# A change to a kernel

A Trainium2 kernel in Tile. Each change is traced through the code before it is run; then its result is given, and at the end why.

## The inputs

From the reference program:

~~~python
kernel_name = 'mk_adj_seq_d4_adj_128_1134f4'
~~~

The reference program's inputs, by name, type and shape:

~~~text
x: float32 [8, 2048, 128]
adj: int32 [2048, 2048]
L0_gnn_Wq: float32 [128, 128]
L0_gnn_Wk: float32 [128, 128]
L0_gnn_Wv: float32 [128, 128]
L0_gnn_Wo: float32 [128, 128]
L0_gnn_bo: float32 [128]
L0_gnn_ln1_g: float32 [128]
L0_gnn_ln1_b: float32 [128]
L0_gnn_W1: float32 [128, 256]
L0_gnn_b1: float32 [256]
L0_gnn_W2: float32 [256, 128]
L0_gnn_b2: float32 [128]
L0_gnn_ln2_g: float32 [128]
L0_gnn_ln2_b: float32 [128]
L1_gnn_Wq: float32 [128, 128]
L1_gnn_Wk: float32 [128, 128]
L1_gnn_Wv: float32 [128, 128]
L1_gnn_Wo: float32 [128, 128]
L1_gnn_bo: float32 [128]
L1_gnn_ln1_g: float32 [128]
L1_gnn_ln1_b: float32 [128]
L1_gnn_W1: float32 [128, 256]
L1_gnn_b1: float32 [256]
L1_gnn_W2: float32 [256, 128]
L1_gnn_b2: float32 [128]
L1_gnn_ln2_g: float32 [128]
L1_gnn_ln2_b: float32 [128]
L2_gnn_W: float32 [128, 128]
L2_gnn_a_src: float32 [128]
L2_gnn_a_dst: float32 [128]
L2_gnn_ln_gamma: float32 [128]
L2_gnn_ln_beta: float32 [128]
L3_gnn_W: float32 [128, 128]
L3_gnn_a_src: float32 [128]
L3_gnn_a_dst: float32 [128]
L3_gnn_ln_gamma: float32 [128]
L3_gnn_ln_beta: float32 [128]
~~~

## The kernel

This version passes the check below. Parts that the changes do not touch are left out, as marked.

~~~python
from contextlib import ExitStack
import concourse.bass as bass
import concourse.tile as tile
from concourse import mybir
from concourse.masks import make_identity
from concourse._compat import with_exitstack
F32 = mybir.dt.float32
F16 = mybir.dt.float16
BF16 = mybir.dt.bfloat16
FP8 = mybir.dt.float8e4
I32 = mybir.dt.int32
AF = mybir.ActivationFunctionType
ALU = mybir.AluOpType
AX = mybir.AxisListType
P = 128
B, N, D = 8, 2048, 128
NT = N // P
NH = 8
HD = 16
FF = 256
NEG = -1e30
CLAMP = 1e29
EPS = 1e-5
SLOPE = 0.2
NB = 8
CHUNK = 4 * NB * (D + 2)
KVB = 6
SCALED = 2
BASE, MANY, FOLD = 28, 16, 2
CAPS = [BASE + FOLD, 23, 21, 20, 19, 18, 18, 17, 16, 16, 15, 14, 14, 13, 12, 11]
EARLY = (((8, 3), (12, 2), (16, 1)), ((8, 3), (12, 1)))
ORDER = {2: ((0, 0, 12), (1, 0, 8), (0, 12, 16), (1, 8, 12)),
         4: ((0, 0, 8), (1, 0, 8), (0, 8, 16), (1, 8, 12))}
SEG = 128
BINS = 64
SUM_MIN, SUM_MAX = 1e-25, 1e30
SCORE_MAX = 80.0
def split(s, n):
    k = -(-s // n)
    return [s // k + (i < s % k) for i in range(k)]
def cut(k, end, n):
    res = []
    for m in split(end - k, n):
        res.append((k, m, False))
        k += m
    return res
def pieces(l, n):
    done, res = [0] * NT, []
    if l > 0:
        for t, k, end in ORDER[n]:
            res += [(t, *c) for c in cut(k, end, n)]
            done[t] = end
    for t in range(NT):
        chunks = cut(done[t], CAPS[t] if t > 0 else BASE, n)
        if t == 0:
            chunks.insert(l == 0, (BASE, FOLD, True))
        res += [(t, *c) for c in chunks]
    return res
@with_exitstack
def sparse_path(ctx: ExitStack, tc: tile.TileContext, ins: dict, out: bass.AP, flag: bass.AP):
    nc = tc.nc
    const = ctx.enter_context(tc.tile_pool(name="const", bufs=1))
    work = ctx.enter_context(tc.tile_pool(name="work", bufs=2))
    small = ctx.enter_context(tc.tile_pool(name="small", bufs=2))
    dram = ctx.enter_context(tc.tile_pool(name="dram", bufs=1, space=bass.MemoryType.DRAM))
    pacc = ctx.enter_context(tc.tile_pool(name="pacc", bufs=2, space=bass.MemoryType.PSUM))
    pw = ctx.enter_context(tc.tile_pool(name="pw", bufs=1, space=bass.MemoryType.PSUM))
    pm = ctx.enter_context(tc.tile_pool(name="pm", bufs=3, space=bass.MemoryType.PSUM))
    def misc():
        return pm.tile([P, 512], F32, tag="m", name="m")
    ident = const.tile([P, P], F32, name="ident")
    make_identity(nc, ident)
    ident_bf = const.tile([P, P], BF16, name="ident_bf")
    nc.vector.tensor_copy(ident_bf, ident)
    ones_bf = const.tile([P, P], BF16, name="ones_bf")
    nc.vector.memset(ones_bf, 1.0)
    center = const.tile([P, P], F32, name="center")
    nc.vector.tensor_scalar_add(center, ident, -1.0 / P)
    onesc = const.tile([P, 1], F32, name="onesc")
    nc.vector.memset(onesc, 1.0)
    half = const.tile([P, 8], F32, name="half")
    nc.vector.memset(half, -0.5)
    spread = const.tile([P, P], F32, name="spread")
# ... lines 84 to 87 left out
    merge = const.tile([P, P], F32, name="merge")
# ... lines 89 to 92 left out
    group = const.tile([P, P // MANY], F32, name="group")
# ... lines 94 to 96 left out
    eps = const.tile([P, 1], F32, name="eps")
    nc.vector.memset(eps, (EPS / D) ** 0.5)
    iota1 = const.tile([P, N], F16, name="iota1")
    nc.gpsimd.iota(iota1, [[1, N]], base=1, channel_multiplier=0, allow_small_or_imprecise_dtypes=True)
    node = const.tile([P, NT], F32, name="node")
    nc.gpsimd.iota(node, [[P, NT]], base=0, channel_multiplier=1, allow_small_or_imprecise_dtypes=True)
    bufs = [const.tile([P, CHUNK], F32, name=f"kv{i}") for i in range(KVB)]
    turn = [-1]
    def buffer():
        turn[0] += 1
        return bufs[turn[0] % KVB]
    kept = [dram.tile([P, B * P], F32, name=f"kept{t}") for t in range(NT)]
    perm = const.tile([P, NT], I32, name="perm")
    lists = const.tile([P, sum(CAPS)], I32, name="lists")
    lmask = const.tile([P, sum(CAPS)], F32, name="lmask")
    first = [sum(CAPS[:t]) for t in range(NT)]
    sorted_lists = const.tile([P, BASE + CAPS[1]], I32, name="sorted_lists")
    ranks = dram.tile([N, 1], F32, name="ranks")
    own = const.tile([P, NT, B], F32, name="own")
    score = const.tile([P, 2, NT, 2 * B], F32, name="score")
    over = const.tile([P, 2, NT], F32, name="over")
    found = dram.tile([N, N // SEG * 8], F32, name="found")
    dmin = const.tile([P, 4, NT], F32, name="dmin")
    dmax = const.tile([P, 4, NT], F32, name="dmax")
    pair = pw.tile([P, 512], F32, name="pair")
    def load(name, shape, src=None):
        t = const.tile(shape, F32, name=f"w_{name}")
        nc.scalar.dma_start(t, ins[name] if src is None else src)
        return t
    spare = [0, work.tile([P, NB * 2 * D], F32, tag="rows", name="spare", bufs=1)]
    def line(n):
        if spare[0] + n > NB * 2 * D:
            spare[:] = [0, work.tile([P, 2, 4, P], F32, tag="hT", name="spare1", bufs=1)]
            spare[1] = spare[1].rearrange("p f b c -> p (f b c)")
        spare[0] += n
        return spare[1][:1, spare[0] - n : spare[0]]
    def row(name, n):
        t = line(n)
        nc.scalar.dma_start(t, ins[name].rearrange("p a b -> p (a b)") if n > D else ins[name])
        return t
    W = {}
# ... lines 138 to 147 left out
    for l in (2, 3):
        W[l] = {
            "h": const.tile([P, D + 2], F32, name=f"w_L{l}_h"),
# ... lines 151 to 155 left out
    last_g = const.tile([P, D], F32, name="last_g")
    last_b = const.tile([P, D], F32, name="last_b")
# ... lines 158 to 161 left out
    def parts(row, k):
        n = row.shape[-1]
        t = const.tile([P, n], BF16, name=f"parts_{k}")
        nc.vector.memset(t, 0.0)
        for i in range(3):
            h = part.bitcast(BF16)[:, :n]
            nc.vector.tensor_copy(h, row)
            nc.vector.tensor_copy(t[32 * i : 32 * i + 1, :], h)
            if i < 2:
                nc.vector.tensor_sub(row, row, h)
        return t
    def fold(w, gain, offset_col, columns):
        pr = pair
        nc.tensor.matmul(pr[:1, :columns], offset_col, w[:, :columns], start=True, stop=True)
        yield
        r = line(columns)
        nc.vector.tensor_copy(r, pr[:1, :columns])
        nc.vector.tensor_scalar_mul(w[:, :columns], w[:, :columns], gain)
        return r
    def centered(w):
        m = small.tile([P, 1], F32, tag="mean", name="mean")
        m = m[: w.shape[0], :]
        nc.vector.tensor_reduce(m, w, axis=AX.X, op=ALU.add)
        nc.vector.tensor_scalar_mul(m, m, -1.0 / D)
        nc.vector.tensor_scalar_add(w, w, m)
    def residual(gain, k):
        t = const.tile([P, P], F32, name=f"res_{k}")
        nc.vector.tensor_scalar_mul(t, center, gain)
        return t
# ... lines 191 to 236 left out
    def width(l):
        return NB * (2 * D if l < 2 else D + 2)
    tables = [dram.tile([N + (l > 1), width(l)], F32, name=f"table{l}") for l in range(4)]
    x_rows = ins["x_nodes"]
    def state_tile():
        return work.tile([P, B, P], F32, tag="xT", name="xT", bufs=3)
    def load_state(t):
        xT = state_tile()
        nc.sync.dma_start(xT.rearrange("p b n -> p (b n)"), kept[t])
        return xT
    def gather(l, index, dst):
        nc.gpsimd.indirect_dma_start(
            out=dst, out_offset=None, in_=tables[l][:, :],
            in_offset=bass.IndirectOffsetOnAxis(ap=index, axis=0),
            bounds_check=N - (l < 2), oob_is_err=False,
        )
    def transpose4(src):
        pt = misc()
        for j in range(4):
            nc.tensor.transpose(pt[:, j * P : (j + 1) * P], src[:, j, :], ident)
        return pt.rearrange("p (b c) -> p b c", c=P)
    def fetch_state(t, box):
        x = work.tile([P, B, D], F32, tag="xn", name="xs", bufs=1)
# ... lines 260 to 264 left out
        for _ in range(3):
# ... lines 266 to 272 left out
    def find_lists(t):
        every = work.tile([P, N // SEG * 8], F32, tag="cand", name="cand", bufs=3)
# ... lines 275 to 278 left out
        for _ in range(12):
            yield
        s = CAPS[t] if t > 0 else BASE + FOLD * (P // MANY)
        rounds = s // 8 + 1
        top = small.tile([P, 48], F32, tag="top", name="top")
        for r in range(rounds):
            nc.vector.max(top[:, 8 * r : 8 * r + 8], every)
            if r + 1 < rounds:
                nc.vector.match_replace(every, top[:, 8 * r : 8 * r + 8], every, 0.0)
# ... lines 288 to 290 left out
        if t == 0:
            few = small.tile([P, 1], F32, tag="few", name="few", bufs=1)
            nc.vector.tensor_single_scalar(few, node[:, 0:1], float(MANY), op=ALU.is_ge)
            nc.vector.scalar_tensor_tensor(
                over[:, 1, 0:1], top[:, BASE : BASE + 1], few, over[:, 1, 0:1],
                op0=ALU.mult, op1=ALU.max,
            )
            pf = misc()[:, : s - BASE]
            nc.tensor.matmul(pf, spread, top[:, BASE:s], start=True, stop=True)
            own = small.tile([P, P // MANY, FOLD], F32, tag="own", name="own", bufs=1)
# ... lines 301 to 303 left out
            )
            s = CAPS[0]
            nc.vector.tensor_reduce(
                top[:, BASE:s], own.rearrange("p g i -> p i g"), axis=AX.X, op=ALU.add
# ... lines 308 to 310 left out
        far = small.tile([P, 48], F32, tag="far", name="far")
# ... lines 312 to 318 left out
    def order_lists(t):
        n = (BASE, CAPS[1])[t]
        mine = lists[:, first[t] : first[t] + n]
        place = small.tile([P, BASE], F32, tag="place", name="place", bufs=1)
# ... lines 323 to 331 left out
        for _ in range(6):
            yield
        key = small.tile([P, 32], F32, tag="key", name="key", bufs=1)
# ... lines 335 to 339 left out
        top = small.tile([P, 48], F32, tag="top", name="top")
        for r in range(0, n, 8):
            nc.vector.max(top[:, r : r + 8], key)
            if r + 8 < n:
                nc.vector.match_replace(key, top[:, r : r + 8], key, 0.0)
        yield
        for i, b in EARLY[t]:
            late = small.tile([P, 1], F32, tag="late", name="late", bufs=1)
# ... lines 348 to 350 left out
            nc.vector.scalar_tensor_tensor(
                over[:, 1, t : t + 1], top[:, i - 1 : i], late, over[:, 1, t : t + 1],
                op0=ALU.mult, op1=ALU.max,
            )
        to = sorted_lists[:, t * BASE : t * BASE + n]
# ... lines 356 to 359 left out
    def folded_sums(w, box):
        columns = w.shape[-1]
        ps = misc()[:, :columns]
        for i in range(FOLD):
            nc.tensor.matmul(ps, merge, w[:, i, :], start=i == 0, stop=i == FOLD - 1)
        box["folded"] = small.tile([P, columns], F32, tag="folded", name="folded", bufs=1)
        nc.scalar.copy(box["folded"], ps)
    def reciprocal_sums(l, t, w, columns, folded):
        sums = small.tile([P, columns], F32, tag="sums", name="sums")
        n = CAPS[t] if t > 0 else BASE
        if l < 2:
            while n > 2:
# ... lines 372 to 379 left out
        if t == 0:
            nc.vector.tensor_add(sums, sums, folded)
        nc.vector.tensor_reduce(dmin[:, l, t : t + 1], sums, axis=AX.X, op=ALU.min)
        nc.vector.tensor_reduce(dmax[:, l, t : t + 1], sums, axis=AX.X, op=ALU.max)
        nc.vector.reciprocal(sums, sums)
        return sums
    def normed(z, dst):
        yield
        ss = small.tile([P, 4], F32, tag="ss", name="ss", bufs=3)
# ... lines 389 to 393 left out
        rs = small.tile([P, 4], F32, tag="rs", name="rs", bufs=3)
# ... lines 395 to 400 left out
    def clear_late():
        rows = rows_of(blocks[0][0])
        nc.vector.memset(rows, 0.0)
        for l in (1, 2, 3):
            for t in range(NT - 3, NT):
                for _ in range(3):
                    yield
                put_rows(l, t, rows)
    def put_rows(l, t, rows):
        nc.gpsimd.indirect_dma_start(
            out=tables[l][:, :],
            out_offset=bass.IndirectOffsetOnAxis(ap=perm[:, t : t + 1], axis=0),
            in_=rows[:, : width(l)], in_offset=None,
        )
    def project(l, i, xT, rows, t):
        w = W[l]
        if l < 2:
            for h in range(0, 4, 2):
# ... lines 419 to 424 left out
                for j in range(2):
                    nc.tensor.matmul(
                        pp[:, j, :], xT[:, i + h + j, :], w["qkv"][:, D:],
                        start=w["bias"] is None and j == 0, stop=True, skip_group_check=True,
                    )
                yield
# ... lines 431 to 460 left out
    def state_done(l, t, box):
        box["halves"] = box.get("halves", 0) + 1
        if box["halves"] == 2:
            if l < 3:
                nc.sync.dma_start(kept[t], box["x"].rearrange("p b n -> p (b n)"))
                put_rows(l + 1, t, box["rows"])
                put[l + 1] += 1
            state(l, t + 3)
    def attention_begin(l, t, box):
# ... lines 470 to 472 left out
        xT = box["x"]
        if t == 0:
            kind = dict(tag="q") if l == 0 else dict(tag="xn", bufs=1)
            qf = work.tile([P, NB, D], F32, name="qf", **kind)
        box["q"] = q = work.tile([P, NB, D], F32, tag="q", name="q")
        for i in range(0, NB, 4):
# ... lines 479 to 484 left out
            for j in range(4):
                nc.tensor.matmul(
                    pq[:, j, :], xT[:, i + j, :], wt["qkv"][:, :D],
                    start=wt["bias"] is None and j == 0, stop=True, skip_group_check=True,
                )
            yield
# ... lines 491 to 503 left out
    def attention_chunk(l, c):
        box, t, k, ns = c["box"], c["t"], c["k"], c["ns"]
        if k == 0:
            box["acc"] = pacc.tile([P, NB // 4, 512], F32, tag="acc", name="acc")
            box["w"] = work.tile([P, max(CAPS), NB * NH], F32, tag="w", name="w")
        acc, w, q = box["acc"], box["w"], box["qf" if c["folded"] else "q"]
        kv = c["buf"].rearrange("p s (b c) -> p s b c", b=NB)
        kk = kv[:, :, :, :D]
        nc.vector.tensor_mul(kk, kk, q[:, None].to_broadcast([P, ns, NB, D]))
        yield
        sc = small.tile([P, 2, NB * NH], F32, tag="sc", name="sc", bufs=3)
        nc.vector.tensor_reduce(
            sc[:, :ns].rearrange("p s (b h) -> p (s b) h", h=NH),
            kk.rearrange("p s b (h j) -> p (s b) h j", h=NH), axis=AX.X, op=ALU.add,
        )
        for i in range(ns):
            at = first[t] + k + i
            nc.scalar.activation(
                w[:, k + i, :], sc[:, i], AF.Exp, bias=lmask[:, at : at + 1], scale=1.0
            )
        yield
        vv = kv[:, :, :, D:].rearrange("p s b (j h) -> p (s b) j h", h=NH)
        nc.vector.tensor_mul(
            vv, vv,
            w[:, k : k + ns, :].rearrange("p s (b h) -> p (s b) h", h=NH)[:, :, None, :]
            .to_broadcast([P, ns * NB, HD, NH]),
        )
        yield
        if c["folded"]:
            folded_sums(w[:, BASE:, :], box)
        for i in range(ns):
            for j in range(NB // 4):
                nc.tensor.matmul(
                    acc[:, j, :], merge if c["folded"] else ident, kv[:, i, 4 * j : 4 * j + 4, D:],
                    start=k + i == 0, stop=c["last"] and i == ns - 1,
                )
            yield
    def sums(l, t, box):
        box["r"] = reciprocal_sums(l, t, box["w"], NB * (NH if l < 2 else 1), box.get("folded"))
    def outputs(l, t, box):
        r, acc = box["r"], box["acc"]
        box["o"] = o = work.tile([P, NB, D], F32, tag="o", name="o", bufs=1)
        if l < 2:
            nc.vector.tensor_mul(
                o.rearrange("p b (j h) -> p b j h", h=NH),
                acc.rearrange("p a (b j h) -> p (a b) j h", j=HD, h=NH),
                r.rearrange("p (b h) -> p b h", h=NH)[:, :, None, :].to_broadcast([P, NB, HD, NH]),
            )
        else:
            nc.vector.tensor_mul(
                o, acc.rearrange("p a (b c) -> p (a b) c", c=D),
                r[:, :, None].to_broadcast([P, NB, D]),
            )
    def rows_of(box):
        if "rows" not in box:
            box["rows"] = work.tile([P, NB * 2 * D], F32, tag="rows", name="rows", bufs=1)
        return box["rows"]
    def attention_tail(l, t, box, i):
        wt = W[l]
        xT = box["x"]
        oT = work.tile([P, 4, P], F32, tag="oT", name="oT")
# ... lines 565 to 577 left out
            )
            nc.tensor.matmul(
                z[:, j, :], oT[:, j, :], wt["o"], start=False, stop=True, skip_group_check=True
            )
        n1 = work.tile([P, 4, D], F32, tag="n", name="n1")
        yield from normed(z, n1)
        n1T = work.tile([P, 4, P], F32, tag="nT", name="n1T")
        pt = transpose4(n1)
        yield
        nc.scalar.copy(n1T, pt)
        yield
        hT = work.tile([P, 2, 4, P], F32, tag="hT", name="hT", bufs=1)
        for f in range(2):
            ph = misc()
            nc.tensor.matmul(
                ph, wt["1"][:, f * P : (f + 1) * P], n1T.rearrange("p b c -> p (b c)"),
                start=True, stop=True,
            )
            yield
            nc.scalar.activation(
                hT[:, f].rearrange("p b c -> p (b c)"), ph, AF.Relu,
                bias=wt["col"][:, 4 + f : 5 + f], scale=1.0,
            )
        yield
        y = misc().rearrange("p (b c) -> p b c", c=D)
        nc.tensor.matmul(
            y, ones_bf, wt["row_y"][:, None, :].to_broadcast([P, 4, D]),
            start=True, stop=False, skip_group_check=True,
        )
        for j in range(4):
            nc.tensor.matmul(
                y[:, j, :], n1T[:, j, :], wt["res2"], start=False, stop=False,
                skip_group_check=True,
            )
            for f in range(2):
                nc.tensor.matmul(
                    y[:, j, :], hT[:, f, j, :], wt["2"][:, f, :], start=False, stop=f == 1,
                    skip_group_check=True,
                )
        n2 = work.tile([P, 4, D], F32, tag="n", name="n2")
        yield from normed(y, n2)
        pt = transpose4(n2)
        yield
        nc.scalar.copy(xT[:, i : i + 4, :], pt)
        yield
        yield from project(l + 1, i, xT, rows_of(box), t)
        yield
        state_done(l, t, box)
    def gat_chunk(l, c):
        box, t, k, ns = c["box"], c["t"], c["k"], c["ns"]
        mine = own[:, t, :]
        if c["folded"]:
            pf = misc()[:, :NB]
            nc.tensor.matmul(pf, spread, mine, start=True, stop=True)
            mine = small.tile([P, NB], F32, tag="mine", name="mine", bufs=1)
            nc.scalar.copy(mine, pf)
            yield
        if k == 0:
            box["acc"] = pacc.tile([P, NB // 4, 512], F32, tag="acc", name="acc")
            at, n = (0 if t % 2 == 0 else 512 - NB * CAPS[t]), CAPS[t]
            box["w"] = pair[:, at : at + NB * n].rearrange("p (s b) -> p s b", b=NB)
        acc, w = box["acc"], box["w"]
        hs = c["buf"]
        wc = w[:, k : k + ns, :]
        wa, wb = hs[:, :, NB * D : NB * (D + 1)], hs[:, :, NB * (D + 1) :]
        nc.vector.tensor_mul(wb, wb, mine[:, None, :].to_broadcast([P, ns, NB]))
        nc.vector.tensor_max(wc, wa, wb)
        if c["folded"]:
            box["wf"] = small.tile([P, FOLD, NB], F32, tag="wf", name="wf", bufs=1)
            nc.vector.tensor_max(box["wf"], wa, wb)
        ws = small.tile([P, 4, SCALED], F32, tag="ws", name="ws", bufs=3)
        nc.vector.tensor_max(
            ws[:, :ns, :], wa[:, :, NB - SCALED :], wb[:, :, NB - SCALED :]
        )
        yield
        hv = hs[:, :, : NB * D].rearrange("p s (b c) -> p s b c", b=NB)
        nv = NB - SCALED
        nc.vector.tensor_mul(
            hv[:, :, :nv, :], hv[:, :, :nv, :], wc[:, :, :nv, None].to_broadcast([P, ns, nv, D])
        )
        for i in range(ns):
            for b in range(nv, NB):
                nc.scalar.mul(hv[:, i, b, :], hv[:, i, b, :], ws[:, i, b - nv : b - nv + 1])
        yield
        left = -(-ns // 2)
        if ns > 1:
            nc.vector.tensor_add(hv[:, : ns - left], hv[:, : ns - left], hv[:, left:ns])
        yield
        if c["folded"]:
            folded_sums(box["wf"], box)
        for i in range(left):
            for j in range(NB // 4):
                nc.tensor.matmul(
                    acc[:, j, :], merge if c["folded"] else ident, hv[:, i, 4 * j : 4 * j + 4, :],
                    start=k + i == 0, stop=c["last"] and i == left - 1,
                )
        yield
    def gat_tail(l, t, box):
        wt = W[l]
        xT = box["x"]
        if l == 2:
            ns = [work.tile([P, 4, D], F32, tag="n", name="n2") for _ in range(2)]
        else:
            n = rows_of(box)[:, : B * D].rearrange("p (b d) -> p b d", d=D)
            ns = [n[:, :4, :], n[:, 4:, :]]
        ys = [None, None]
        ss = small.tile([P, 8], F32, tag="ss", name="ss", bufs=3)
        rs = small.tile([P, 8], F32, tag="rs", name="rs", bufs=3)
        def added(h):
            ys[h] = y = misc().rearrange("p (b c) -> p b c", c=D)
            nc.tensor.matmul(
                y, ones_bf, wt["row_z"][:, None, :].to_broadcast([P, 4, D]),
                start=True, stop=False, skip_group_check=True,
            )
            nc.tensor.matmul(
                y, ident, box["o"][:, 4 * h : 4 * h + 4, :], start=False, stop=False,
                skip_group_check=True,
            )
            for j in range(4):
                nc.tensor.matmul(
                    y[:, j, :], xT[:, 4 * h + j, :], wt["res1"], start=False, stop=True,
                    skip_group_check=True,
                )
        def squares(h):
            for j in range(4):
                nc.scalar.activation(
                    ns[h][:, j, :], ys[h][:, j, :], AF.Square, bias=eps, scale=D**-0.5,
                    accum_out=ss[:, 4 * h + j : 4 * h + j + 1],
                )
        def scaled(h):
            for j in range(4):
                at = 4 * h + j
                nc.scalar.mul(ns[h][:, j, :], ys[h][:, j, :], rs[:, at : at + 1])
        def half_rows(h):
            scaled(h)
            yield
            pt = transpose4(ns[h])
            yield
            nc.scalar.copy(xT[:, 4 * h : 4 * h + 4, :], pt)
            yield
            yield from project(3, 4 * h, xT, rows_of(box), t)
            yield
            state_done(l, t, box)
        added(0)
        yield
        squares(0)
        added(1)
        yield
        squares(1)
        nc.gpsimd.tensor_tensor(rs, ss, half, op=ALU.pow)
        for _ in range(3):
            yield
        if l == 2:
            parts = [half_rows(0), later(2, lambda: half_rows(1))]
            while parts:
                advance(parts)
                yield
        else:
            scaled(0)
            yield
            scaled(1)
            for _ in range(3):
                yield
            nc.vector.tensor_mul(n, n, last_g[:, None, :].to_broadcast([P, B, D]))
            yield
            nc.vector.tensor_add(n, n, last_b[:, None, :].to_broadcast([P, B, D]))
            yield
            nc.gpsimd.indirect_dma_start(
                out=out, out_offset=bass.IndirectOffsetOnAxis(ap=perm[:, t : t + 1], axis=0),
                in_=n.rearrange("p b d -> p (b d)"), in_offset=None,
            )
            state_done(l, t, box)
            state_done(l, t, box)
    def start():
        adj = [bufs[3 + i // 2][:, i % 2 * N : (i % 2 + 1) * N].bitcast(I32) for i in range(6)]
        xs = [bufs[0][:, i * B * D : (i + 1) * B * D] for i in range(4)]
        xTs = [bufs[1][:, i * B * D : (i + 1) * B * D] for i in range(4)]
        tops = [bufs[2][:, i * width(0) : (i + 1) * width(0)] for i in range(2)]
        for i in range(3):
            nc.gpsimd.memset(bufs[i][:, 2 * N :], 0.0)
        falling = small.tile([P, BINS], F16, tag="falling", name="falling", bufs=1)
        nc.gpsimd.iota(
            falling, [[-1, BINS]], base=N, channel_multiplier=0,
            allow_small_or_imprecise_dtypes=True,
        )
        earlier = small.tile([P, P], BF16, tag="earlier", name="earlier", bufs=1)
        nc.vector.tensor_scalar(
            earlier, iota1[:, :P], node[:, 0:1], 1.0, op0=ALU.subtract, op1=ALU.is_gt
        )
        steps = small.tile([P, NT + 1], F32, tag="steps", name="steps", bufs=1)
        nc.gpsimd.iota(
            steps, [[P, NT + 1]], base=0, channel_multiplier=0, allow_small_or_imprecise_dtypes=True
        )
        def load_adj(t):
            if t < NT:
                nc.sync.dma_start(adj[t % 6], ins["adj"][t * P : (t + 1) * P, :])
        def load_x(t):
            if t < NT:
                nc.sync.dma_start(xs[t % 4], x_rows[t * P : (t + 1) * P, :])
        def turned(t):
            return xTs[t % 4].rearrange("p (b n) -> p b n", n=P)
        def turn_x(t):
            if t < 0:
                return
            xn = xs[t % 4].rearrange("p (b d) -> p b d", d=D)
            for i in range(0, B, 4):
                nc.scalar.copy(turned(t)[:, i : i + 4, :], transpose4(xn[:, i : i + 4, :]))
            load_x(t + 4)
        def first_rows(t):
            if t < 0:
                return
            xT = turned(t)
            for i in range(0, B, 4):
                for _ in project(0, i, xT, tops[t % 2], t):
                    pass
            nc.scalar.dma_start(tables[0][t * P : (t + 1) * P, :], tops[t % 2])
        none = small.tile([P, NT], F32, tag="none", name="none", bufs=1)
        left = small.tile([P, NT], F32, tag="left", name="left", bufs=1)
        same = small.tile([P, NT, BINS], BF16, tag="same", name="same", bufs=1)
        more = small.tile([P, NT, BINS], BF16, tag="more", name="more", bufs=1)
        places = pacc.tile([P, NT, BINS], F32, tag="acc", name="places")
        hb = NT // 2
        def add(lhsT, rhs, a, b):
            for i in range(0, NT, hb):
                lo, hi = max(a, i), min(b, i + hb)
                if lo < hi:
                    nc.tensor.matmul(
                        places[:, lo:hi, :], lhsT, rhs[:, None, :].to_broadcast([P, hi - lo, BINS]),
                        start=False, stop=False, skip_group_check=True,
                    )
        nil = small.tile([P, 1], F32, tag="nil", name="nil", bufs=1)
        nc.vector.memset(nil, 0.0)
        zero = small.tile([P, BINS], BF16, tag="zero", name="zero", bufs=1)
        nc.vector.memset(zero, 0.0)
        for i in range(0, NT, hb):
            nc.tensor.matmul(
                places[:, i : i + hb, :], ones_bf, zero[:, None, :].to_broadcast([P, hb, BINS]),
                start=True, stop=False, skip_group_check=True,
            )
        def zeros(src, dst):
            junk = work.tile([P, src.shape[-1]], BF16, tag="o", name="junk", bufs=1)
            nc.scalar.activation(junk, src, AF.Relu, bias=onesc, scale=-1.0, accum_out=dst)
        def neighbours(t):
            val = work.tile([P, max(CAPS), NB * NH], F32, tag="w", name="val")
            val = val.rearrange("p s c -> p (s c)").bitcast(F16)[:, :N]
            nc.vector.scalar_tensor_tensor(
# ... lines 824 to 827 left out
            cand = work.tile([P, N // SEG, 8], F32, tag="cand", name="cand", bufs=3)
            for i in range(N // SEG):
                nc.vector.max(cand[:, i, :], val[:, i * SEG : (i + 1) * SEG])
            every = cand.rearrange("p a b -> p (a b)")
            nc.gpsimd.dma_start(found[t * P : (t + 1) * P, :], every)
            return lambda: zeros(every, left[:, t : t + 1])
        def count(t):
            d = small.tile([P, 1], F32, tag="d", name="d")
            nc.vector.tensor_scalar_max(d, none[:, t : t + 1], float(N - BINS + 1))
            nc.vector.tensor_scalar(same[:, t], falling, d, None, op0=ALU.is_equal)
            nc.vector.tensor_scalar(more[:, t], falling, d, None, op0=ALU.is_gt)
            add(ones_bf, more[:, t], 0, NT)
            add(earlier, same[:, t], t, t + 1)
            add(ones_bf, same[:, t], t + 1, NT)
# ... lines 842 to 863 left out
        rank = small.tile([P, NT], F32, tag="rank", name="rank", bufs=1)
# ... lines 865 to 870 left out
        lo1 = small.tile([P, NT], F32, tag="lo1", name="lo1", bufs=1)
# ... lines 872 to 876 left out
        both = small.tile([P, NT, 2, NT], BF16, tag="both", name="both", bufs=1)
# ... lines 878 to 882 left out
        for t in range(NT):
            low = small.tile([P, P], BF16, tag="low", name="low", bufs=3)
# ... lines 885 to 889 left out
        part1 = small.tile([P, NT], F32, tag="part1", name="part1", bufs=1)
# ... lines 891 to 893 left out
        nc.vector.scalar_tensor_tensor(
            over[:, 0, :], left, float(N - N // SEG * 8), none, op0=ALU.add, op1=ALU.subtract
        )
        next(weights, None)
        threads.append(find_lists(0))
        advance(threads)
        next(weights, None)
        for i in (3, 4, 5):
            nc.scalar.copy(bufs[i], nil.to_broadcast([P, CHUNK]))
        for l in (2, 3):
            nc.sync.dma_start(tables[l][N : N + 1, :], bufs[5][:1, : width(l)])
    def verdict():
        ok = small.tile([P, 5], F32, tag="ok", name="ok", bufs=1)
        every = score.rearrange("p a t b -> p (a t b)")
        nc.vector.tensor_reduce(ok[:, 3:4], every, axis=AX.X, op=ALU.max)
        nc.vector.tensor_reduce(ok[:, 4:5], every, axis=AX.X, op=ALU.min)
        nc.vector.tensor_single_scalar(ok[:, 3:4], ok[:, 3:4], SCORE_MAX, op=ALU.is_le)
        nc.vector.tensor_single_scalar(ok[:, 4:5], ok[:, 4:5], -SCORE_MAX, op=ALU.is_ge)
        nc.vector.tensor_mul(ok[:, 3:4], ok[:, 3:4], ok[:, 4:5])
        nc.vector.tensor_reduce(ok[:, 0:1], dmin.rearrange("p a b -> p (a b)"), axis=AX.X, op=ALU.min)
        nc.vector.tensor_reduce(ok[:, 1:2], dmax.rearrange("p a b -> p (a b)"), axis=AX.X, op=ALU.max)
        nc.vector.tensor_reduce(ok[:, 2:3], over.rearrange("p a b -> p (a b)"), axis=AX.X, op=ALU.max)
        nc.vector.tensor_single_scalar(ok[:, 0:1], ok[:, 0:1], SUM_MIN, op=ALU.is_ge)
        nc.vector.tensor_single_scalar(ok[:, 1:2], ok[:, 1:2], SUM_MAX, op=ALU.is_le)
        nc.vector.tensor_single_scalar(ok[:, 2:3], ok[:, 2:3], 0.0, op=ALU.is_le)
        nc.vector.tensor_mul(ok[:, 0:1], ok[:, 0:1], ok[:, 1:2])
        nc.vector.tensor_mul(ok[:, 0:1], ok[:, 0:1], ok[:, 2:3])
        nc.vector.tensor_mul(ok[:, 0:1], ok[:, 0:1], ok[:, 3:4])
        pk = misc()
        nc.tensor.matmul(pk[:1, :1], ok[:, 0:1], onesc, start=True, stop=True)
        bad = small.tile([1, 1], I32, tag="bad", name="bad", bufs=1)
        nc.vector.tensor_scalar(bad, pk[:1, :1], -1.0, float(P), op0=ALU.mult, op1=ALU.add)
        nc.sync.dma_start(flag, bad)
    threads = []
    tails = []
    put = [NT, 0, 0, 0]
    every = []
    blocks = [[{} for _ in range(NT)] for _ in range(4)]
    for l in range(4):
        per = 2 if l < 2 else 4
        for t, k, ns, folded in pieces(l, per):
            c = dict(l=l, t=t, k=k, ns=ns, folded=folded, box=blocks[l][t])
            c["last"] = not folded and k + ns == (CAPS[t] if t > 0 else BASE)
            c["run"] = (attention_chunk if l < 2 else gat_chunk)(l, c)
            every.append(c)
    now = [0, 0]
    beat = [0]
    def advance(group):
        for g in list(group):
            if next(g, 0) == 0:
                group.remove(g)
    def fetch():
        while now[1] < len(every):
            c = every[now[1]]
            l, t, k, ns = c["l"], c["t"], c["k"], c["ns"]
            if now[1] - now[0] > (4 if now[1] >= KVB and every[now[1] - KVB]["l"] > 1 else 3):
                return
            resorted = l > 0 and t < 2 and not c["folded"]
            need = NT - max([b for end, b in EARLY[t] if k + ns <= end] + [0] if resorted else [0])
            if put[l] < need:
                return
            c["buf"] = buffer()[:, : ns * width(l)].rearrange("p (s c) -> p s c", s=ns)
            for i in range(ns):
                at = t * BASE if resorted else first[t]
                index = (sorted_lists if resorted else lists)[:, at + k + i : at + k + i + 1]
                gather(l, index, c["buf"][:, i])
            now[1] += 1
    def hurry():
        c = every[min(now[0], len(every) - 1)]
        return c["l"] == 2 and c["t"] == NT - 1 or c["l"] > 1 and put[c["l"]] < NT
    def slot():
        advance(threads)
        advance(tails)
        fetch()
        beat[0] += 1
        if beat[0] % 3 == 0 and hurry():
            advance(tails)
    def drain():
        while threads or tails:
            advance(threads)
            advance(tails)
    def later(n, make):
        for _ in range(n):
            yield
        yield from make()
    def tail(l, t, box):
        for _ in range(2 if l < 2 else 3):
            yield
        outputs(l, t, box)
        if l < 2:
            tails.append(later(1, lambda: attention_tail(l, t, box, 0)))
            tails.append(later(4, lambda: attention_tail(l, t, box, 4)))
        else:
            tails.append(later(1, lambda: gat_tail(l, t, box)))
        yield
    def state(l, t):
        if t >= NT:
            l, t = l + 1, t - NT
        if l == 0:
            threads.append(fetch_state(t, blocks[l][t]))
        elif l < 4:
            blocks[l][t].update(x=load_state(t), ready=True)
    def begin(c):
        if c["l"] < 2:
            threads.append(attention_begin(c["l"], c["t"], c["box"]))
    def chunk(i):
        return every[i] if 0 <= i < len(every) else dict(l=None, k=None, last=False, folded=False)
    def go(c, times=1):
        for _ in range(times if c["l"] is not None else 0):
            next(c["run"], None)
    def layers():
        state(0, 0)
        drain()
        fetch()
        begin(every[0])
        for _ in weights:
            pass
        drain()
        threads.append(find_lists(1))
        for i in range(len(every) + 2):
            now[0] = i
            fetch()
            c2, c1, c, n1, n2 = (chunk(i + j) for j in range(-2, 3))
            if c["k"] == 0:
                l, t = c["l"], c["t"]
                if l == 0:
                    if t + 2 < NT:
                        threads.append(find_lists(t + 2))
                    if t == 0:
                        state(0, 1)
                        threads.append(later(12, lambda: state(0, 2) or iter(())))
                        threads.append(later(12, clear_late))
                    if t in (2, 6):
                        threads.append(order_lists(t // 4))
                while l < 2 and "asked" not in c["box"]:
                    slot()
            while i < len(every) and now[1] <= i:
                slot()
            if n2["k"] == 0:
                begin(n2)
            if c2["l"] in (0, 1):
                go(c2)
                if c2["last"]:
                    threads.append(tail(c2["l"], c2["t"], c2["box"]))
            if n1["l"] in (2, 3) and n1["folded"]:
                go(n1)
            if c1["l"] in (2, 3) and c1["last"]:
                sums(c1["l"], c1["t"], c1["box"])
            go(c)
            slot()
            go(c)
            slot()
            if c1["l"] in (0, 1) and c1["last"]:
                sums(c1["l"], c1["t"], c1["box"])
            go(c1, 2)
            if c1["l"] in (2, 3) and c1["last"]:
                threads.append(tail(c1["l"], c1["t"], c1["box"]))
            slot()
        verdict()
        drain()
    weights = prepare()
    with tc.manual_schedule():
        start()
        layers()
@with_exitstack
def general_path(ctx: ExitStack, tc: tile.TileContext, ins: dict, out: bass.AP):
    nc = tc.nc
    x_in, adj = ins["x"], ins["adj"]
    B, N, D = x_in.shape
    NT = N // P
    CH = 512
    NCH = N // CH
    TPC = CH // P
    const = ctx.enter_context(tc.tile_pool(name="const", bufs=1))
    work = ctx.enter_context(tc.tile_pool(name="work", bufs=1))
    small = ctx.enter_context(tc.tile_pool(name="small", bufs=2))
    ps = ctx.enter_context(tc.tile_pool(name="ps", bufs=3, space=bass.MemoryType.PSUM))
    po = ctx.enter_context(tc.tile_pool(name="po", bufs=2, space=bass.MemoryType.PSUM))
    def big_psum():
        return ps.tile([P, 2, CH], F32, tag="s", name="s")
    ident = const.tile([P, P], F32, name="ident")
    make_identity(nc, ident)
    ident_bf = const.tile([P, P], BF16, name="ident_bf")
    nc.vector.tensor_copy(ident_bf, ident)
    ident_neg = const.tile([P, P], BF16, name="ident_neg")
    nc.vector.tensor_scalar_mul(ident_neg, ident, NEG)
    sel = const.tile([P, 4, 32], F32, name="sel")
# ... lines 1081 to 1084 left out
    one_col = const.tile([P, 1], F32, name="one_col")
# ... lines 1086 to 1088 left out
    one_row = const.tile([P, 256], F32, name="one_row")
    nc.vector.memset(one_row, 0.0)
    nc.vector.memset(one_row.rearrange("p (h r) -> p h r", r=32)[:, :, HD : HD + 1], 1.0)
    ones1 = const.tile([1, P], F32, name="ones1")
    nc.vector.memset(ones1, 1.0)
    half = const.tile([P, NT], F32, name="half")
    nc.vector.memset(half, -0.5)
    def load_x(b):
        xt = work.tile([P, NT, D], F32, tag="x", name=f"x{b}", bufs=2)
        nc.sync.dma_start(xt, x_in[b].rearrange("(t p) d -> p t d", p=P))
        return xt
    x_next = load_x(0)
    def bcast(name):
        t = const.tile([P, D], F32, name=name)
        src = ins[name]
        nc.gpsimd.dma_start(
            t, bass.AP(tensor=src.tensor, offset=src.offset, ap=[[0, P], [1, D]])
        )
        return t
    def attn_weights(l):
        w = {}
        for k in ("Wq", "Wk", "Wv"):
            t = const.tile([P, 256], F32, name=f"L{l}_{k}")
# ... lines 1112 to 1117 left out
        wo = const.tile([P, 2, D], F32, name=f"L{l}_Wo")
        nc.gpsimd.memset(wo, 0.0)
        for h in range(NH):
            nc.gpsimd.dma_start(
                wo[32 * (h % 4) : 32 * (h % 4) + HD, h // 4, :],
# ... lines 1123 to 1126 left out
        FF = ins[f"L{l}_gnn_W1"].shape[1]
        w["W1"] = const.tile([P, FF], F32, name=f"L{l}_W1")
        nc.gpsimd.dma_start(w["W1"], ins[f"L{l}_gnn_W1"])
        w["W2"] = const.tile([P, FF // P, D], F32, name=f"L{l}_W2")
# ... lines 1131 to 1133 left out
        w["b1"] = const.tile([P, FF // P], F32, name=f"L{l}_b1")
# ... lines 1135 to 1138 left out
        w["b2"] = const.tile([1, D], F32, name=f"L{l}_b2")
# ... lines 1140 to 1143 left out
    def gat_weights(l):
        w = {"W": const.tile([P, D], F32, name=f"L{l}_W")}
        nc.gpsimd.dma_start(w["W"], ins[f"L{l}_gnn_W"])
        w["a"] = const.tile([P, 2], F32, name=f"L{l}_a")
        for i, k in enumerate(("a_src", "a_dst")):
            nc.gpsimd.dma_start(w["a"][:, i : i + 1], ins[f"L{l}_gnn_{k}"][:, None])
        for k in ("ln_gamma", "ln_beta"):
            w[k] = bcast(f"L{l}_gnn_{k}")
        return w
    W = {0: attn_weights(0), 1: attn_weights(1), 2: gat_weights(2), 3: gat_weights(3)}
    mask_n = const.tile([P, NT, N], FP8, name="mask_n")
    mask_t = const.tile([P, NT, N], FP8, name="mask_t")
    for t in range(NT):
        a = work.tile([P, 2, 1024], I32, tag="qt" if t % 2 else "kt", name="adj_i")
        nc.sync.dma_start(a, adj[t * P : (t + 1) * P, :].rearrange("p (a b) -> p a b", a=2))
        m = work.tile([P, N], BF16, tag="p", name="mask_bf", bufs=6)
# ... lines 1160 to 1163 left out
        pt = ps.tile([P, NT, P], BF16, tag="s", name="mask_tp")
# ... lines 1165 to 1169 left out
    def layer_norm(xc, k, g, b):
        st = small.tile([P, k, 6], F32, tag="st", name="st")
        mv = small.tile([P, k, 2], F32, tag="mv", name="mv")
# ... lines 1173 to 1175 left out
        rs = small.tile([P, k], F32, tag="rs", name="rs")
# ... lines 1177 to 1185 left out
    def transposed(x):
        xT = work.tile([P, N], F32, tag="xT", name="xT")
        for q in range(2):
            pt = big_psum().rearrange("p a b -> p (a b)")
            for i in range(8):
                nc.tensor.transpose(pt[:, i * P : (i + 1) * P], x[:, 8 * q + i, :], ident)
            nc.any.tensor_copy(xT[:, q * 1024 : (q + 1) * 1024], pt)
        return xT
    def attention(x, w):
        xT = transposed(x)
        qT = work.tile([P, 2, N], F32, tag="qt", name="qT")
        kT = work.tile([P, 2, N], F32, tag="kt", name="kT")
        v = work.tile([P, NT, 256], F32, tag="v", name="v")
# ... lines 1199 to 1238 left out
        pm = work.tile([P, NT, NH, NCH], F32, tag="pm", name="pm")
        for g in range(2):
            for t in range(NT):
                for c in range(NCH):
                    tiles = scores(qT, kT, t * P, c * CH, g, mask_n[:, t, c * CH : (c + 1) * CH])
                    for i in range(2):
                        h = 4 * g + 2 * i
                        nc.vector.tensor_reduce(
                            pm[:, t, h : h + 2, c], tiles[i], axis=AX.X, op=ALU.max
                        )
        nm = small.tile([P, NT, NH], F32, tag="nm", name="nm", bufs=1)
        nc.vector.tensor_reduce(nm, pm, axis=AX.X, op=ALU.max, negate=True)
        for g in range(2):
            aug = work.tile([P, NT, 4, 32], F32, tag="xT", name="aug")
# ... lines 1253 to 1265 left out
        def tail(c, oT):
            rec = work.tile([P, 2, CH], F32, tag="rec", name="rec")
            pb = big_psum()
            for g in range(2):
                nc.tensor.matmul(
                    pb[:, g, :], sel.rearrange("p a b -> p (a b)"), oT[:, g, :],
                    start=True, stop=True,
                )
            nc.vector.reciprocal(rec, pb)
            nc.vector.tensor_mul(oT, oT, rec)
            yield
            xc = x[:, c * TPC : (c + 1) * TPC, :]
            pz = po.tile([P, TPC, D], F32, tag="o", name="pz")
            for i in range(TPC):
                for g in range(2):
                    nc.tensor.matmul(
                        pz[:, i, :], oT[:, g, i * P : (i + 1) * P], w["Wo"][:, g, :],
                        start=g == 0, stop=g == 1,
                    )
            nc.vector.tensor_add(xc, xc, pz)
            layer_norm(xc, TPC, w["ln1_g"], w["ln1_b"])
            yield
            pt = po.tile([P, CH], F32, tag="o", name="pt")
            for i in range(TPC):
                nc.tensor.transpose(pt[:, i * P : (i + 1) * P], xc[:, i, :], ident)
            x1T = work.tile([P, CH], F32, tag="x1T", name="x1T")
            nc.vector.tensor_copy(x1T, pt)
            yield
            ph = big_psum()
            hT = work.tile([P, 2, CH], F32, tag="hT", name="hT")
            for f in range(2):
                nc.tensor.matmul(
                    ph[:, f, :], w["W1"][:, f * P : (f + 1) * P], x1T, start=True, stop=True
                )
                nc.vector.tensor_scalar(
                    hT[:, f, :], ph[:, f, :], w["b1"][:, f : f + 1], 0.0,
                    op0=ALU.add, op1=ALU.max,
                )
            yield
            py = po.tile([P, TPC, D], F32, tag="o", name="py")
            for i in range(TPC):
                for f in range(2):
                    nc.tensor.matmul(
                        py[:, i, :], hT[:, f, i * P : (i + 1) * P], w["W2"][:, f, :],
                        start=f == 0, stop=False,
                    )
                nc.tensor.matmul(py[:, i, :], ones1, w["b2"], start=False, stop=True)
            nc.vector.tensor_add(xc, xc, py)
            layer_norm(xc, TPC, w["ln2_g"], w["ln2_b"])
        def times_v(acc, g, mt, pr):
            for j in range(4):
                nc.tensor.matmul(
                    acc[32 * j : 32 * j + 32, :],
                    v[:, mt, g * P + 32 * j : g * P + 32 * j + 32], pr[j // 2][:, j % 2, :],
                    start=mt == 0, stop=mt == NT - 1, tile_position=(0, 32 * j),
                )
        ending = None
        late = None
        for c in range(NCH):
            oT = work.tile([P, 2, CH], F32, tag="oT", name="oT", bufs=2)
            for g in range(2):
                acc = po.tile([P, CH], F32, tag="o", name="acc")
                for mt in range(NT):
                    tiles = scores(kT, qT, mt * P, c * CH, g, mask_t[:, mt, c * CH : (c + 1) * CH])
                    pr = []
                    for i in range(2):
                        e = work.tile([P, 2, CH], F32, tag="p", name="e", bufs=6)
# ... lines 1333 to 1336 left out
                    late = (acc, g, mt, pr)
                    if ending is not None and mt % 3 == 2:
                        ending = ending if next(ending, 0) is None else None
                times_v(*late)
# ... lines 1341 to 1346 left out
        for _ in ending:
            pass
    def gat(x, w):
        xT = transposed(x)
        pair = work.tile([P, 2, N], F32, tag="qt", name="hT_row")
        rows = work.tile([P, 2, N], F32, tag="kt", name="rows")
        h = work.tile([P, NT, D + 1], F32, tag="v", name="h")
# ... lines 1354 to 1371 left out
        s = small.tile([P, 2, NT], F32, tag="s_col", name="s_col")
        pp = po.tile([P, NT, 2], F32, tag="o", name="ps_col")
# ... lines 1374 to 1378 left out
        def as_row(dst, col):
            for q in range(2):
                pr = big_psum().rearrange("p a b -> p (a b)")
                for i in range(8):
                    t = 8 * q + i
                    nc.tensor.transpose(
                        pr[:, i * P : (i + 1) * P], col[:, t : t + 1].to_broadcast([P, P]), ident
                    )
                nc.any.tensor_copy(dst[:, q * 1024 : (q + 1) * 1024], pr)
        as_row(row_s, s[:, 1, :])
        mj = small.tile([P, NT, 2], F32, tag="mj", name="mj", bufs=1)
        for t in range(NT):
            for q in range(2):
                sl = slice(q * 1024, (q + 1) * 1024)
                z = work.tile([P, 1024], F32, tag="p", name="z", bufs=6)
                nc.vector.scalar_tensor_tensor(
                    z, mask_n[:, t, sl], NEG, row_s[:, sl], op0=ALU.mult, op1=ALU.add
                )
                nc.vector.tensor_reduce(mj[:, t, q : q + 1], z, axis=AX.X, op=ALU.max)
        m = small.tile([P, NT], F32, tag="m", name="m", bufs=1)
        nc.vector.tensor_reduce(m, mj, axis=AX.X, op=ALU.max)
        nc.vector.tensor_scalar_max(m, m, -CLAMP)
        nc.vector.tensor_add(m, m, s[:, 0, :])
        lm = small.tile([P, NT], F32, tag="lm", name="lm", bufs=1)
        nc.vector.scalar_tensor_tensor(lm, m, SLOPE, m, op0=ALU.mult, op1=ALU.max)
        ca = small.tile([P, NT], F32, tag="ca", name="ca", bufs=1)
        nc.vector.tensor_sub(ca, s[:, 0, :], lm)
        cb = small.tile([P, NT], F32, tag="cb", name="cb", bufs=1)
# ... lines 1407 to 1411 left out
        s02 = small.tile([P, NT], F32, tag="s02", name="s02")
        nc.vector.tensor_scalar_mul(s02, s[:, 1, :], SLOPE)
        HW = 1024
        for q in range(N // HW):
            sl = slice(q * HW, (q + 1) * HW)
            acc = [big_psum().rearrange("p a (b c) -> p a b c", b=2) for _ in range(2)]
            for mt in range(NT):
                e = work.tile([P, HW], F32, tag="p", name="eb", bufs=6)
# ... lines 1420 to 1422 left out
                nc.vector.scalar_tensor_tensor(
                    e, rows[:, 0, sl], s[:, 1, mt : mt + 1], e, op0=ALU.add, op1=ALU.max
                )
                nc.vector.scalar_tensor_tensor(
# ... lines 1427 to 1429 left out
                for i in range(HW // P):
                    a = acc[i // 4]
                    nc.tensor.matmul(
                        a[:, i % 4 // 2, i % 2, : D + 1], e[:, i * P : (i + 1) * P], h[:, mt, :],
                        start=mt == 0 and i % 2 == 0, stop=mt == NT - 1, skip_group_check=True,
                    )
            for k in range(2):
                a = acc[k].rearrange("p a b c -> p (a b) c")
                r = small.tile([P, 4], F32, tag="r", name="r")
# ... lines 1439 to 1457 left out
_ATTN = ("Wq", "Wk", "Wv", "Wo", "bo", "ln1_g", "ln1_b", "W1", "b1", "W2", "b2", "ln2_g", "ln2_b")
_GAT = ("W", "a_src", "a_dst", "ln_gamma", "ln_beta")
_INS = (
# ... lines 1461 to 1464 left out
def layouts(inputs):
# ... lines 1466 to 1468 left out
    for l in (0, 1):
        w = {k: a[f"L{l}_gnn_{k}"] for k in _ATTN}
        def heads_last(m):
            return m.reshape(D, NH, HD).transpose(0, 2, 1).reshape(D, D)
        more[f"L{l}_qkv"] = np.concatenate([w["Wq"], w["Wk"], heads_last(w["Wv"])], axis=1)
        more[f"L{l}_o"] = w["Wo"].reshape(NH, HD, D).transpose(1, 0, 2).reshape(D, D)
        more[f"L{l}_w2"] = w["W2"].reshape(2, P, D).transpose(1, 0, 2)
        more[f"L{l}_col"] = np.stack(
# ... lines 1477 to 1485 left out
def kernel(**inputs):
# ... lines 1487 to 1492 left out
    for name, a in laid.items():
        arrays[f"in_{name}_dram"] = a
        aps[name] = nc.dram_tensor(
            f"in_{name}_dram", a.shape, mybir.dt.from_np(a.dtype), kind="ExternalInput"
        ).ap()
    out = nc.dram_tensor("out_dram", [N, B * D], F32, kind="ExternalOutput").ap()
    with tile.TileContext(nc) as tc:
        with tc.tile_pool(name="flag", bufs=1, space=bass.MemoryType.DRAM) as fp:
            flag = fp.tile([1, 1], I32, name="flag")
# ... lines 1502 to 1509 left out
~~~

## The check

Each version is built for the chip and then run in the instruction-level simulator with its race detector on. The run must end, and the outputs must be finite and agree with the reference within bounds. A version can fail by a data race, a semaphore race, a deadlock, NaN or inf, wrong values, a read of memory that it has not written, or a refusal by the build. The simulator fills memory that was never written with NaN and refuses most reads of bytes that still belong to an earlier tile. Tile gives a tile its slot at its first write; tiles of one tag take their slots in the order in which the code first writes them, while other ready work may be reordered; a deadlock over slots is found when the kernel is built.

## Change 1, to the kernel above

~~~diff
--- before.py
+++ after.py
@@ -659,9 +659,10 @@
             for b in range(nv, NB):
                 nc.scalar.mul(hv[:, i, b, :], hv[:, i, b, :], ws[:, i, b - nv : b - nv + 1])
         yield
-        left = -(-ns // 2)
-        if ns > 1:
-            nc.vector.tensor_add(hv[:, : ns - left], hv[:, : ns - left], hv[:, left:ns])
+        pairs = min(ns // 2, 1) if l == 3 and k % 8 == 0 else ns // 2
+        left = ns - pairs
+        if pairs > 0:
+            nc.vector.tensor_add(hv[:, :pairs], hv[:, :pairs], hv[:, left:ns])
         yield
         if c["folded"]:
             folded_sums(box["wf"], box)
@@ -736,7 +737,7 @@
             scaled(0)
             yield
             scaled(1)
-            for _ in range(3):
+            for _ in range(5):
                 yield
             nc.vector.tensor_mul(n, n, last_g[:, None, :].to_broadcast([P, B, D]))
             yield
@@ -977,7 +978,7 @@
             yield
         yield from make()
     def tail(l, t, box):
-        for _ in range(2 if l < 2 else 3):
+        for _ in range(2 if l < 2 else 3 if t > NT - 4 else 5):
             yield
         outputs(l, t, box)
         if l < 2:
~~~

### Trace

1. Hunks.
- `gat_chunk`: alters the pair count, touching slices of `hv` and the number of matmuls into `acc` (pool `pacc`).
- `gat_tail`, layer 3: two more yields between `scaled(1)` and the gain multiply. `n` stays live longer, and it is the `rows` tile (`bufs=1`).
- `tail`: layers 2 and 3 wait 5 advances instead of 3 for t ≤ 12. `acc` (2 slots), `r` (tag `sums`, 2 slots) and `o` (1 slot) are read or written later.

2. Does the partial pairing lose or double a neighbour? For l=3, k=0, ns=4: pairs=1, left=3, so hv[0] += hv[3] and matmuls run over i=0,1,2. For k=4, ns=4: pairs=2, left=2, as before. Folded k=28 has ns=2, pairs=1, left=1. For ns=3, pairs=1 and left=2. `start=k + i == 0` and `stop=... i == left - 1` still mark the first and last matmul. Every row is summed once, and hv[3] was already scaled by `nc.vector.tensor_mul` and `nc.scalar.mul`. This closes.

3. Does `acc` survive the later `outputs`? Each step of `layers` has three `slot()` calls. If block t's last chunk is i-1, `threads.append(tail(...))` precedes the last slot of step i. Five yields put `outputs` at the sixth advance, the second slot of step i+2. Block t+1 has at least 3 chunks, so block t+2 writes its `acc` at step i+3 or later. At t=0 with l>0, block 1 still has `cut(12, 23, 4)`, i.e. 3 chunks, before block 2. Across layers, t=13..15 keep 3. The `acc` order holds, and `sums` has two slots, so `r` also holds.

4. Is `o` overwritten early? With `outputs` at slot S, `later(1, ...)` yields in S, `added(0)` runs at S+1 and `added(1)` at S+2. The next `outputs` comes at S+7 or later: 9 slots per 3-chunk block, less 2 at the change of delay. No conflict.

5. Next, `rows` in layer 3. `ns` are views of `rows_of(box)`, so `squares(0)` on ScalarE is the first write of the tile. Timetable of one tail from S: `added(0)` S+1; `squares(0)` S+2; `squares(1)` and `nc.gpsimd.tensor_tensor(rs, ss, half, op=ALU.pow)` S+3; `scaled(0)` S+6; `scaled(1)` S+7. The old wait then gave multiply S+10, add S+11, output DMA S+12. The new wait gives multiply S+12, add S+13, `nc.gpsimd.indirect_dma_start(out=out, ...)` S+14.

6. Distance between tails. Block 14 has 12 entries, 3 chunks, hence 9 slots; t=13 and t=14 both use delay 3, so S'=S+9. `hurry()` is false here, since l is 3 and `put[3]` is already NT, and fetching stays ahead, so no extra slots appear. Block 14 has `squares(0)` at S'+2=S+11 and `pow` at S'+3=S+12.

7. Was the old code already crossed? Its `squares(0)` of 14 (S+11) precedes the DMA of 13 (S+12), so ScalarE merely waits for the slot. At S+12 `advance(tails)` visits block 13 first: the DMA enters the GpSimd queue ahead of block 14's `pow`. The DMA needs only the VectorE add from S+11, so it drains. That order was just sufficient.

8. New order for 13 to 14: GpSimd receives `pow` of 14 at S+12 and the DMA of 13 at S+14. `pow` reads `ss`, whose `accum_out` comes from `squares` of 14. `squares(0)` needs the single `rows` slot, still held by 13 until its DMA has read it. That DMA stands behind `pow` in the same queue. The Trainium skill's PSUM page states that the ScalarE, VectorE and GpSimdE queues are strict FIFO. The cycle is closed: `squares`(14) → DMA(13) → `pow`(14) → `squares`(14).

9. An earlier occurrence, 12 to 13: block 13 has 13 entries, 4 chunks, 12 slots; the delay falls from 5 to 3, so S'=S+10. `squares(0)` of 13 is at S+12, `pow` at S+13, the DMA of 12 at S+14. The same cycle appears one block sooner. For 8→9 up to 11→12, S'=S+12: `squares(0)` and the DMA share slot S+14 with the older tail first, which is sound.

10. Could reordering lift the DMA over `pow`? The body runs under `with tc.manual_schedule():`, so the printed order is taken as each engine's order. Left-out parts (`project`, `normed`) are not on this layer-3 path.

11. Weighing: the pairing is arithmetically sound and the `acc` reads stay ordered. The single `rows` slot with the delayed output DMA forms a wait cycle on every run, first between blocks 12 and 13 of layer 3. The forecast is a deadlock, probably found at build.

Verdict before the run: it deadlocks (chance of passing: 6 in 100).

### Result

The version deadlocked.

~~~text
DeadlockException: Deadlock detected!
Tile rows_17701 (needed by I-17727, InstActivation from kernel.py::704) is waiting for a slot of tag 'rows' (without tag= or offset=, a tile's tag is its name) of pool 'work' (bufs=1); all of that tag's slots are held by rows_17573.
Tile xT_18119 (needed by I-18120, InstDMACopy from kernel.py::245) is waiting for a slot of tag 'xT' (without tag= or offset=, a tile's tag is its name) of pool 'work' (bufs=3); all of that tag's slots are held by xT_17272, xT_17778, xT_17885.
If the tiles on a line above must be live at the same time, raise bufs= for their tag or give some of them another tag.
  line 1500, in kernel: with tile.TileContext(nc) as tc:
~~~

## Trying a fix

Step 8 names the cycle, but it closes earlier than steps 8 and 9 place it: at blocks 0 and 1 of layer 3. After block 0's last chunk, `ORDER[4]` leaves block 1 only entries 12 to 23, three chunks and nine slots; both delays are 5. So `squares(0)` (line 704, `rows_17701`) comes at S+11, `pow` at S+12, and the DMA that frees `rows_17573` only at S+14. Three later xT tiles, up to `xT_18119`, fit this pair; after block 12 only one load remains. The xT line follows from the stall. The `range(5)` in `gat_tail` set it off. A repair must issue the DMA no later than S+12 at every nine-slot gap. Restoring that wait does so without a second `rows` tile.

~~~diff
--- before.py
+++ after.py
@@ -738,5 +738,5 @@
             yield
             scaled(1)
-            for _ in range(5):
+            for _ in range(3):
                 yield
             nc.vector.tensor_mul(n, n, last_g[:, None, :].to_broadcast([P, B, D]))
~~~

The output DMA returns to S+12. At the nine-slot gaps (0 to 1, 13 to 14, 14 to 15) the older tail advances first, so its DMA precedes the next `pow`; at 12 to 13 the gap is ten and `pow` comes at S+13. The partial pairing and the longer delay in `tail` stay. The remaining risk is a layer-2 order in left-out `project`, though its smallest gap is still nine slots and `acc` keeps its margin. Chance of passing: 90 in 100.

The patched version passed the check.

The run confirms that the restored wait closes the deadlock and that the pairing and the `tail` delay pass together; neither was tested alone, nor was the patched version run on a chip. The patch cures the fault and gives up the later output DMA. "12 to 23" should end at 22: `cut(12, 23, 4)` excludes 23. "Must" is too strong: a second `rows` slot is another place, if SBUF has room. The project risk was a guess at left-out lines.

## Why change 1 failed

The rule, from the code and the message: where a tag has one slot and `manual_schedule` fixes each engine's order, the next tile's first write must not come ahead, through a chain of queues and data dependencies, of the last use that frees that slot. Before the change, `pow` and the older block's DMA met at S+12, and `advance(tails)` took the older tail first.

The message shows the slot wait but not the queue edge, and its block numbers are inferred.

On a chip. The build stops while the instructions are being ordered, so no program exists and nothing reaches a chip.

The trace in hindsight. The forecast was right. Steps 5 and 8 decided it. Step 9 is right that 12 to 13 would close the cycle before 13 to 14, but it looks no further back than block 8. Step 11's "first between blocks 12 and 13" is false: block 0 to block 1 has nine slots with equal delays, so S'=S+9. The reading of the xT tiles in the try, though an inference, also speaks against 12 and 13. Step 10 leans on `manual_schedule` without printed proof; the results agree with it but do not show the queue edge. The doubt about when the fault is found is settled: while the kernel is built. That the patched version passes with the longer `tail` delay and the pairing kept agrees with steps 2 to 4.

To carry over. When a yield count delays the last use of a `bufs=1` tile, recount the next block's first write and its queued dependants for every block pair, including reordered early pieces, not just the short final blocks.
